# A change to a kernel

A Trainium2 kernel in Tile. Each change is traced through the code before it is run; then its result is given, and at the end why.

## The kernel

This version passes the check below. Parts that the changes do not touch are left out, as marked.

~~~python
from contextlib import ExitStack
import concourse.bass as bass
import concourse.tile as tile
from concourse import mybir
from concourse.masks import make_identity
from concourse._compat import with_exitstack
F32 = mybir.dt.float32
BF16 = mybir.dt.bfloat16
AF = mybir.ActivationFunctionType
ALU = mybir.AluOpType
AX = mybir.AxisListType
HEADS = 8
DH = 64
EPS = 1e-5
FMAX = 3.4028234663852886e38
RND = 12582912.0
GROUP = 4
CAPS = (192,) * 8 + (128,) * 8
F16 = mybir.dt.float16
F8 = mybir.dt.float8e4
def order_batches(ctx, tc, sh, mask, x, context):
    nc = tc.nc
    P = 128
    B, J = mask.shape
    S = x.shape[1]
    NJ = 6
    TJ = J // NJ
    const = sh.const
    sel = ctx.enter_context(tc.tile_pool(name="sel", bufs=1))
    ps = ctx.enter_context(tc.tile_pool(name="ps_sel", bufs=1, space=bass.MemoryType.PSUM))
    m8 = sel.tile([B, J], mask.dtype, name="m8")
    nc.sync.dma_start(m8, mask)
    m = sel.tile([B, J], F16, name="m")
    def numbers(tile, pattern, base, step):
        nc.gpsimd.iota(
            tile, pattern=pattern, base=base, channel_multiplier=step, allow_small_or_imprecise_dtypes=True
        )
    number = sel.tile([B, 1], F32, name="number")
    numbers(number, [[0, 1]], 0, 1)
    across = sel.tile([B, B], F32, name="across")
    numbers(across, [[1, B]], 0, 0)
    number_of = sel.tile([B, P], F16, name="number_of")
    numbers(number_of, [[0, P]], 0, 1)
    spread_no = sel.tile([P, 4, 8], F32, name="spread_no")
    start = sel.tile([P, B], F32, name="start")
    numbers(start, [[-S, B]], 0, 0)
    at = sel.tile([P, 4, 8], F32, name="at_token")
    numbers(at, [[7 * P, 4], [P, 8]], 0, 1)
    def spread(dst, src, first, second):
        by4 = src.rearrange("p (g s) -> p g s", s=4)
        first.tensor_copy(
            dst.rearrange("p g (s two) -> p g s two", two=2), by4.unsqueeze(3).to_broadcast([P, 4, 4, 2])
        )
        first.tensor_copy(dst[96:128, :, 1:2], by4[96:128, :, 1:2])
        first.tensor_copy(dst[64:128, :, 3:4], by4[64:128, :, 2:3])
        second.tensor_copy(dst[32:64, :, 5:6], by4[32:64, :, 3:4])
        second.tensor_copy(dst[64:128, :, 5:6], by4[64:128, :, 3:4])
    sh.place = const.tile([P, 192], BF16, name="place")
    sh.place_f = const.tile([P, 320], BF16, name="place_f")
    spread(spread_no, start, nc.gpsimd, nc.gpsimd)
    nc.gpsimd.tensor_tensor(at, at, spread_no, ALU.add)
    tri = sel.tile([TJ, TJ], BF16, name="tri")
    nc.gpsimd.memset(tri, 1.0)
    nc.gpsimd.affine_select(
        out=tri, in_=tri, compare_op=ALU.is_ge, fill=0.0, base=0, pattern=[[1, TJ]], channel_multiplier=-1
    )
    sh.one = one = const.tile([TJ, TJ], BF16, name="one")
    nc.gpsimd.memset(one, 1.0)
    cap = sel.tile([1, B], F32, name="cap")
    nc.gpsimd.memset(cap[:, :8], CAPS[0] + 0.5)
    nc.gpsimd.memset(cap[:, 8:], CAPS[8] + 0.5)
    kept = sel.tile([B, 1], F32, name="kept_of")
    nc.vector.tensor_reduce(kept, m8, AX.X, ALU.add)
    nc.scalar.copy(m, m8)
    numbers(sh.place, [[1, 192]], 0, 0)
    numbers(sh.place_f[:, :192], [[1, 192]], 0, 0)
    numbers(sh.place_f[:, 192:], [[1, P]], 0, 0)
    key = sel.tile([B, 1], F32, name="key")
    nc.vector.scalar_tensor_tensor(key, kept, float(B), number, ALU.mult, ALU.add)
    diag = sel.tile([B, B], F32, name="diag")
    keyed = nc.vector.tensor_scalar(diag, sh.ident[:B, :B], key, None, ALU.mult).ins
    pk = ps.tile([B, B], F32, name="pk")
    nc.tensor.matmul(pk, lhsT=sh.ones[:B, :B], rhs=diag, start=True, stop=True)
    above = sel.tile([B, B], F32, name="above")
    nc.vector.tensor_scalar(above, pk, key, None, ALU.is_gt)
    rank = sel.tile([B, 1], F32, name="rank")
    nc.vector.tensor_reduce(rank, above, AX.X, ALU.add)
    perm = sel.tile([B, B], F16, name="perm")
    nc.vector.tensor_scalar(perm, across, rank, None, ALU.is_equal)
    kept_bc = sel.tile([B, P], F16, name="kept_bc")
    with tc.issue_after(keyed):
        nc.vector.tensor_scalar(kept_bc, sh.ones[:B, :], kept, None, ALU.mult)
        nc.vector.tensor_copy(sh.ident16, sh.ident)
    po = ps.tile([P, 2, B], F32, name="po")
    nc.tensor.matmul(po[:, 0, :], lhsT=kept_bc, rhs=perm, start=True, stop=True)
    nc.tensor.matmul(po[:, 1, :], lhsT=number_of, rhs=perm, start=True, stop=True)
    pm = ps.tile([P, NJ, B], F32, name="pm")
    for n in range(NJ):
        nc.tensor.matmul(pm[:TJ, n, :], lhsT=m[:, n * TJ : (n + 1) * TJ], rhs=perm, start=True, stop=True)
    mT = sel.tile([TJ, NJ, B], BF16, name="mT")
    nc.scalar.copy(mT, pm[:TJ])
    pc = ps.tile([P, NJ, B], F32, name="pc")
    nc.tensor.matmul(pc[:TJ], lhsT=tri, rhs=mT, start=True, stop=False)
    for k in range(1, NJ):
        nc.tensor.matmul(pc[:TJ, k:, :], lhsT=one, rhs=mT[:, : NJ - k, :], start=False, stop=(k == NJ - 1))
    sh.upto = const.tile([TJ, NJ, B], F32, name="upto")
    nc.scalar.copy(sh.upto, pc[:TJ])
    sh.slots = const.tile([P, 2, B], F32, name="slots")
    nc.vector.tensor_copy(sh.slots, po)
    odd = sel.tile([1, 2, B], F32, name="odd")
    nc.vector.tensor_tensor(odd[:, 0, :], sh.slots[0:1, 0, :], cap, ALU.is_gt)
    nc.vector.tensor_scalar(odd[:, 1, :], sh.slots[0:1, 0, :], 0.5, None, ALU.is_lt)
    odds = sel.tile([1, 1], F32, name="odds")
    nc.vector.tensor_reduce(odds, odd, AX.XY, ALU.add)
    n_odd = const.tile([1, 1], mybir.dt.int32, name="n_odd")
    nc.vector.tensor_copy(n_odd, odds)
    sh.first = const.tile([P, B], F32, name="first")
    nc.scalar.activation(sh.first, sh.slots[:, 1, :], AF.Copy, scale=float(J))
    where = sel.tile([P, 4, 8], F32, name="where")
    spread(where, sh.slots[:, 1, :], nc.vector, nc.gpsimd)
    sh.token = const.tile([P, 4, 8], mybir.dt.int32, name="token")
    nc.vector.scalar_tensor_tensor(
        sh.token.rearrange("p g t -> p (g t)"),
        where.rearrange("p g t -> p (g t)"),
        float(S),
        at.rearrange("p g t -> p (g t)"),
        ALU.mult,
        ALU.add,
    )
    sh.n_odd = nc.values_load(n_odd[0:1, 0:1], min_val=0, max_val=2 * B)
class Shared:
    pass
@with_exitstack
def flamingo_gated_kernel(
    ctx: ExitStack,
    tc: tile.TileContext,
    x: bass.AP,
    context: bass.AP,
    mask: bass.AP,
    g_xattn: bass.AP,
    g_ffn: bass.AP,
    w_q: bass.AP,
    w_k: bass.AP,
    w_v: bass.AP,
    w_o: bass.AP,
    b_o: bass.AP,
    w1: bass.AP,
    b1: bass.AP,
    w2: bass.AP,
    b2: bass.AP,
    out: bass.AP,
):
    nc = tc.nc
    P = 128
    D = x.shape[2]
    C = context.shape[2]
    FF = w1.shape[0]
    ND, NC, NF = D // P, C // P, FF // P
    sh = Shared()
    sh.FF, sh.D = FF, D
    sh.const = const = ctx.enter_context(tc.tile_pool(name="const", bufs=1))
    sh.w1_dram, sh.w2_dram = w1, w2
    sh.ident = const.tile([P, P], F32, name="ident")
    sh.ident16 = const.tile([P, P], BF16, name="ident16")
    sh.ones = const.tile([P, P], F32, name="ones")
    sh.mhalf = const.tile([P, 2], F32, name="mhalf")
    sh.wk = const.tile([P, NC, D], F32, name="wk_sb")
    sh.wv = const.tile([P, NC, D], F32, name="wv_sb")
    sh.wq = const.tile([P, ND, D], F32, name="wq_sb")
    sh.wo = const.tile([P, ND, D], F32, name="wo_sb")
    sh.w1T = const.tile([P, ND, FF], F8, name="w1T")
    sh.w2T = const.tile([P, NF, D], F8, name="w2T")
    sh.bo = const.tile([P, D], F32, name="bo_bc")
    sh.b1 = const.tile([P, FF], F32, name="b1_bc")
    sh.b2 = const.tile([P, D], F32, name="b2_bc")
    sh.tgates = const.tile([P, 2], F32, name="tgates")
    gates = const.tile([P, 2], F32, name="gates")
    nc.gpsimd.memset(sh.ones, 1.0)
    make_identity(nc, sh.ident)
    with ExitStack() as stage:
        order_batches(stage, tc, sh, mask, x, context)
    nc.gpsimd.memset(sh.mhalf, -0.5)
    nc.sync.dma_start(sh.wq, w_q.rearrange("(c p) i -> p c i", p=P))
# ... lines 184 to 187 left out
    nc.scalar.activation(sh.tgates, gates, AF.Tanh)
    def late_loads(crossed):
        nc.sync.dma_start(sh.bo, b_o.partition_broadcast(P))
        nc.sync.dma_start(sh.b2, b2.partition_broadcast(P))
        by = w_o.rearrange("(c p) i -> p c i", p=P)
        if crossed:
            h = P // 2
            nc.sync.dma_start(sh.wo[:, 0:2, :], by[:, 0:2, :])
            nc.sync.dma_start(sh.wo[:h, 2:4, :], by[h:, 2:4, :])
            nc.sync.dma_start(sh.wo[h:, 2:4, :], by[:h, 2:4, :])
        else:
            nc.sync.dma_start(sh.wo, by)
        nc.sync.dma_start(sh.b1, b1.partition_broadcast(P))
    with tc.If(sh.n_odd == 0) as few:
        with ExitStack() as stage:
            compact_path(stage, tc, sh, x, context, out, late_loads)
    with few.Else():
        with ExitStack() as stage:
            late_loads(False)
            dense_path(stage, tc, sh, x, context, mask, out)
def ternary_weights(tc, sh, gen, evict):
    nc = tc.nc
    P = 128
    FF, D = sh.FF, sh.D
    w1, w2, w1T, w2T, ones, ident16, const = sh.w1_dram, sh.w2_dram, sh.w1T, sh.w2T, sh.ones, sh.ident16, sh.const
    inv_sw = []
    with tc.tile_pool(name="prep", bufs=2) as prep:
        NPC = 4
        W = FF * D // P // NPC
        for wi, wsrc in enumerate((w1, w2)):
            raws = []
            sums = const.tile([P, NPC], F32, name=f"wsums_{wi}")
            for k in range(NPC):
                raw = prep.tile([P, W], F32, tag="raw", name=f"raw_{wi}_{k}", bufs=6)
                rows = wsrc.shape[0] // NPC
                nc.sync.dma_start(
                    raw.rearrange("p (a d) -> p a d", d=wsrc.shape[1]),
                    wsrc[k * rows : (k + 1) * rows, :].rearrange("(a p) d -> p a d", p=P),
                )
                nc.vector.tensor_reduce(
                    sums[:, k : k + 1], raw, AX.X, ALU.add, apply_absolute_value=True
                )
                raws.append(raw)
            tot = const.tile([P, 1], F32, name=f"wtot_{wi}")
            nc.vector.tensor_reduce(tot, sums, AX.X, ALU.add)
            pt = gen([P, 1], F32, f"wtotp_{wi}")
            nc.tensor.matmul(pt, lhsT=ones, rhs=tot, start=True, stop=True)
            mean = const.tile([P, 1], F32, name=f"wmean_{wi}")
            nc.vector.tensor_scalar(mean, pt, 1.0 / (FF * D), 1e-5, ALU.mult, ALU.max)
            sw = const.tile([P, 1], F32, name=f"sw_{wi}")
            nc.vector.reciprocal(sw, mean)
            isw = const.tile([P, 1], F32, name=f"isw_{wi}")
            nc.vector.reciprocal(isw, sw)
            inv_sw.append(isw)
            for k in range(NPC):
                raw = raws[k]
                nc.vector.tensor_scalar(raw, raw, sw, -1.0, ALU.mult, ALU.max)
                nc.vector.tensor_scalar(raw, raw, 1.0, RND, ALU.min, ALU.add)
                wq16 = prep.tile([P, W], BF16, tag="wq16", name=f"wq16_{wi}_{k}")
                nc.scalar.activation(wq16, raw, AF.Copy, bias=-RND)
                if wi == 0:
                    for half in range(2):
# ... lines 250 to 257 left out
                        )
                else:
                    for half in range(2):
                        pt = gen([P, 8, P], BF16, f"w2p_{k}_{half}")
# ... lines 262 to 266 left out
def dense_path(ctx, tc, sh, x, context, mask, out):
    nc = tc.nc
    P = 128
    B, S, D = x.shape
    _, J, C = context.shape
    FF = sh.FF
    NQ = 2
    TQ = S // NQ
    NJ = 6
    TJ = J // NJ
    JH = J // 2
    ND = D // P
    NC = C // P
    NF = FF // P
    NP = HEADS // 2
    NB = 512
# ... lines 283 to 286 left out
    pa = ctx.enter_context(tc.tile_pool(name="pa", bufs=1))
    ps_sim = ctx.enter_context(tc.tile_pool(name="ps_sim", bufs=2, space=bass.MemoryType.PSUM))
    ps_gen = ctx.enter_context(tc.tile_pool(name="ps_gen", bufs=3, space=bass.MemoryType.PSUM))
    ps_av = ctx.enter_context(tc.tile_pool(name="ps_av", bufs=1, space=bass.MemoryType.PSUM))
    turn = [0]
    def evict(dst, src):
        turn[0] += 1
        kind = {"saturate": False} if dst.dtype == F8 else {}
        if turn[0] % 2:
            nc.vector.tensor_copy(dst, src, **kind)
        else:
            nc.scalar.copy(dst, src, **kind)
    def gen(shape, dtype, name):
        return ps_gen.tile(shape, dtype, tag="gen", name=name)
    def load_context(b):
        ctx_sb = pa.tile([TJ, NJ, C], F32, tag="ctx", name=f"ctx_{b}")
        nc.sync.dma_start(ctx_sb, context[b].rearrange("(n p) c -> p n c", p=TJ))
        return ctx_sb
    ctx0 = load_context(0)
    live = {}
    def steps_context(b, ctx_sb=None):
        st = live.setdefault(b, {})
        def load():
            st["ctx"] = ctx_sb if ctx_sb is not None else load_context(b)
            st["ctxT"] = pa.tile([P, NC, J], F32, tag="ctxT", name=f"ctxT_{b}")
            st["kT"] = pa.tile([P, NP, J], F32, tag="kv", name=f"kT_{b}", bufs=3)
        def trans(c, h):
            pt = gen([P, JH], F32, f"ctxp_{b}_{c}_{h}")
            for n in range(3):
                nc.tensor.transpose(
                    pt[:, n * TJ : (n + 1) * TJ],
                    st["ctx"][:, 3 * h + n, c * P : (c + 1) * P],
                    ident[:TJ, :TJ],
                )
            evict(st["ctxT"][:, c, h * JH : (h + 1) * JH], pt)
        def keys(p, h):
            pk = gen([P, JH], F32, f"kp_{b}_{p}_{h}")
            for c in range(NC):
                nc.tensor.matmul(
                    pk,
                    lhsT=wk_sb[:, c, p * P : (p + 1) * P],
                    rhs=st["ctxT"][:, c, h * JH : (h + 1) * JH],
                    start=(c == 0),
                    stop=(c == NC - 1),
                )
            evict(st["kT"][:, p, h * JH : (h + 1) * JH], pk)
# ... lines 333 to 336 left out
    def values(b):
        st = live[b]
        v_sb = pa.tile([TJ, NJ, D], F32, tag="kv", name=f"v_{b}", bufs=3)
# ... lines 340 to 355 left out
    pb = ctx.enter_context(tc.tile_pool(name="pb", bufs=1))
    def small(name, n=1):
        return pb.tile([TQ, n], F32, tag=f"s{n}", name=name, bufs=24 if n == 1 else 4)
    def rsqrt_into(dst, src, scale):
        nc.gpsimd.tensor_scalar(dst, src, scale, EPS, ALU.mult, ALU.add)
        nc.gpsimd.tensor_tensor(dst, dst, mhalf[:TQ, 0:1], ALU.pow)
    def layernorm(dst, src, name):
        stats = small(f"bs_{name}", 6)
        nc.vector.bn_stats(stats, src)
        mv = small(f"mv_{name}", 2)
        nc.vector.bn_aggr(mv, stats)
        rstd = small(f"rs_{name}")
        rsqrt_into(rstd, mv[:, 1:2], 1.0)
        nc.vector.tensor_scalar(dst, src, mv[:, 0:1], rstd, ALU.subtract, ALU.mult)
    def row(name):
        return pb.tile([TQ, D], F32, tag="row", name=name, bufs=4)
    def steps_query(b):
        st = live.setdefault(b, {})
        def load():
            st["y"] = []
            for q in range(NQ):
                y = pb.tile([TQ, D], F32, tag="y", name=f"y_{b}_{q}", bufs=2 * GROUP + 2)
                nc.sync.dma_start(y, x[b, q * TQ : (q + 1) * TQ, :])
                st["y"].append(y)
            mb = pb.tile([TQ, J], F32, tag="mask", name=f"mask_{b}", bufs=2)
            nc.gpsimd.dma_start(mb, mask[b].partition_broadcast(TQ))
            nc.gpsimd.tensor_scalar(mb, mb, -1.0, FMAX, ALU.add, ALU.mult)
            st["mask"] = mb
            st["qT"] = pb.tile([P, NP, S], F32, tag="qT", name=f"qT_{b}", bufs=2)
            st["xn"] = []
        def norm(q):
            xn = row(f"xn_{b}_{q}")
            layernorm(xn, st["y"][q], f"x_{b}_{q}")
            st["xn"].append(xn)
        def trans(q):
            if q == 0:
                st["xnT"] = pb.tile([P, ND, S], F32, tag="xnT", name=f"xnT_{b}", bufs=1)
            pt = gen([P, ND, TQ], F32, f"xnp_{b}_{q}")
            for d in range(ND):
                nc.tensor.transpose(
                    pt[:, d, :], st["xn"][q][:, d * P : (d + 1) * P], ident[:TQ, :TQ]
                )
            evict(st["xnT"][:, :, q * TQ : (q + 1) * TQ], pt)
        def query(p):
            pq = gen([P, S], F32, f"qp_{b}_{p}")
            for d in range(ND):
                nc.tensor.matmul(
                    pq,
                    lhsT=wq_sb[:, d, p * P : (p + 1) * P],
                    rhs=st["xnT"][:, d, :],
                    start=(d == 0),
                    stop=(d == ND - 1),
                )
            nc.scalar.mul(st["qT"][:, p, :], pq, DH**-0.5)
# ... lines 410 to 414 left out
    def scores(b, q, p):
        st = live[b]
        sims = [
            ps_sim.tile([TQ, 2, NB], F32, tag="sim", name=f"sim_{b}_{q}_{p}_{j}") for j in range(2)
# ... lines 419 to 428 left out
        if p == 0:
            st["sum", q] = pb.tile([TQ, HEADS], F32, tag="sum", name=f"sum_{b}_{q}", bufs=3)
        probs = []
        for j in range(2):
            pr = pb.tile([TQ, J], F32, tag="p", name=f"p_{b}_{q}_{p}_{j}", bufs=4)
# ... lines 434 to 450 left out
    def weighted(b, q, p, probs):
        st = live[b]
        pT = []
        for g in range(3):
            pt = gen([TJ, 4, TQ], F32, f"ptp_{b}_{q}_{p}_{g}")
            for i in range(4):
                j, n = divmod(4 * g + i, NJ)
                nc.tensor.transpose(
                    pt[:, i, :], probs[j][:, n * TJ : (n + 1) * TJ], ident[:TQ, :TQ]
                )
            t = pb.tile([TJ, 4, TQ], F32, tag="pT", name=f"pT_{b}_{q}_{p}_{g}", bufs=4)
            evict(t, pt)
            pT.append(t)
        if p == 0:
            st["av", q] = ps_av.tile([TQ, D], F32, tag="av", name=f"av_{b}_{q}")
        for j in range(2):
            h = 2 * p + j
            for n in range(NJ):
                g, i = divmod(NJ * j + n, 4)
                nc.tensor.matmul(
                    st["av", q][:, h * DH : (h + 1) * DH],
                    lhsT=pT[g][:, i, :],
                    rhs=st["v"][:, n, h * DH : (h + 1) * DH],
                    start=(n == 0),
                    stop=(n == NJ - 1),
                )
        if p == NP - 1:
            rec = pb.tile([TQ, HEADS], F32, tag="sum", name=f"rec_{b}_{q}", bufs=3)
            nc.vector.reciprocal(rec, st["sum", q])
            xo = row(f"xo_{b}_{q}")
            nc.vector.tensor_tensor(
                xo.rearrange("t (h d) -> t h d", h=HEADS),
                st["av", q].rearrange("t (h d) -> t h d", h=HEADS),
                rec.unsqueeze(2).to_broadcast([TQ, HEADS, DH]),
                ALU.mult,
            )
            st["xo", q] = xo
    def project(b, q):
# ... lines 489 to 494 left out
        xoT = pb.tile([P, ND, TQ], F32, tag="pT", name=f"xoT_{b}_{q}", bufs=4)
# ... lines 496 to 505 left out
    def quant_scales(src, ss, junk, n, isw, name):
# ... lines 507 to 514 left out
        nc.vector.reciprocal(sa, m)
        nc.vector.tensor_scalar(sa, sa, 127.0, None, ALU.mult)
        c = small(f"c_{name}")
        nc.vector.reciprocal(c, sa)
        nc.vector.tensor_scalar(c, c, isw[:TQ], None, ALU.mult)
        return r, sa, c
    def ffn_norm(b, q):
        nm = f"{b}_{q}"
        f = {}
        xn = row(f"fx_{nm}")
        layernorm(xn, live[b]["y"][q], f"f_{nm}")
        xq = pb.tile([TQ, D], BF16, tag="xq", name=f"xq_{nm}", bufs=2)
        r, sa, f["c1"] = quant_scales(xn, small(f"ss1_{nm}"), xq, D, inv_sw[0], f"1_{nm}")
        nc.vector.tensor_scalar(xn, xn, r, sa, ALU.mult, ALU.mult)
        nc.vector.tensor_scalar(xq, xn, RND, -RND, ALU.add, ALU.add)
        f["xq"] = xq
        return f
    def ffn_up(b, q, f):
# ... lines 533 to 536 left out
        xqT = pb.tile([P, ND, TQ], BF16, tag="xqT", name=f"xqT_{nm}", bufs=2)
        evict(xqT, pt)
        h = pa.tile([TQ, FF], F32, tag="kv", name=f"h_{nm}", bufs=3)
        for g in range(FF // (2 * NB)):
            ph = ps_sim.tile([TQ, 2, NB], F32, tag="sim", name=f"hp_{nm}_{g}")
# ... lines 542 to 556 left out
        hq = pb.tile([TQ, FF], BF16, tag="hq", name=f"hq_{nm}", bufs=2)
# ... lines 558 to 562 left out
    def ffn_down(b, q, f):
        nm = f"{b}_{q}"
        hqT = pb.tile([P, NF, TQ], BF16, tag="hqT", name=f"hqT_{nm}", bufs=1)
        for g in range(NF // 8):
            pt = gen([P, 8, TQ], BF16, f"hqp_{nm}_{g}")
            for i in range(8):
                at = (8 * g + i) * P
                nc.tensor.transpose(pt[:, i, :], f["hq"][:, at : at + P], ident16[:TQ, :TQ])
            evict(hqT[:, 8 * g : 8 * g + 8, :], pt)
        po = gen([TQ, D], F32, f"fp_{nm}")
        for k in range(NF):
            nc.tensor.matmul(
                po, lhsT=hqT[:, k, :], rhs=w2T[:, k, :], start=(k == 0), stop=(k == NF - 1)
            )
        o = row(f"fo_{nm}")
        nc.vector.scalar_tensor_tensor(o, po, f["c2"], b2_bc, ALU.mult, ALU.add)
        nc.vector.scalar_tensor_tensor(o, o, tgates[:, 1:2], live[b]["y"][q], ALU.mult, ALU.add)
        nc.sync.dma_start(out[b, q * TQ : (q + 1) * TQ, :], o)
    for step in steps_query(0):
        step()
    NU = NQ * NP
    for g0 in range(0, B, GROUP):
        batches = range(g0, g0 + GROUP)
        units = [(b, q, p) for b in batches for q in range(NQ) for p in range(NP)]
        probs = scores(*units[0])
        todo = []
        late = []
        for i, (b, q, p) in enumerate(units):
            if q == 0 and p == 0:
                if "v" not in live[b]:
                    values(b)
                todo = steps_context(b + 1) + steps_query(b + 1) if b + 1 < B else []
            u = q * NP + p
            n = -(-len(todo) // (NU - u))
            for step in todo[:n]:
                step()
            todo = todo[n:]
            after = scores(*units[i + 1]) if i + 1 < len(units) else None
            while late:
                project(*late.pop())
            weighted(b, q, p, probs)
            if p == NP - 1:
                late.append((b, q))
            probs = after
        while late:
            project(*late.pop())
        tiles = [(b, q) for b in batches for q in range(NQ)]
        f = {0: ffn_norm(*tiles[0])}
        for t in range(len(tiles) + 1):
            if t + 1 < len(tiles):
                f[t + 1] = ffn_norm(*tiles[t + 1])
            if t < len(tiles):
                ffn_up(*tiles[t], f[t])
            if t > 0:
                ffn_down(*tiles[t - 1], f.pop(t - 1))
        for b in batches:
            del live[b]
def compact_path(ctx, tc, sh, x, context, out, late_loads):
    nc = tc.nc
    P = 128
    B, S, D = x.shape
    _, J, C = context.shape
    FF = sh.FF
    NQ = 2
    TQ = S // NQ
    NJ = 6
    TJ = J // NJ
    ND = D // P
    NC = C // P
    NF = FF // P
    NP = HEADS // 2
    NB = 512
    NTOK = B * S // P
    RING = 4 * S
    I32 = mybir.dt.int32
    I16 = mybir.dt.int16
    ident, ident16 = sh.ident, sh.ident16
    w1T, w2T = sh.w1T, sh.w2T
    pa = ctx.enter_context(tc.tile_pool(name="pa", bufs=1))
    ps_sim = ctx.enter_context(tc.tile_pool(name="ps_sim", bufs=2, space=bass.MemoryType.PSUM))
    ps_gen = ctx.enter_context(tc.tile_pool(name="ps_gen", bufs=4, space=bass.MemoryType.PSUM))
    load = {"v": 0.0, "s": 0.0}
    latest = {}
    def evict(dst, src, cols):
        kind = {"saturate": False} if dst.dtype == F8 else {}
        v, s = 80 + 1.2 * cols, 90 + 1.0 * cols
        if load["v"] + v <= load["s"] + s:
            load["v"] += v
            latest["v"] = nc.vector.tensor_copy(dst, src, **kind).ins
        else:
            load["s"] += s
            latest["s"] = nc.scalar.copy(dst, src, **kind).ins
    def gen(shape, dtype, name):
        return ps_gen.tile(shape, dtype, tag="gen", name=name)
    def wide(shape, dtype, name):
        return ps_sim.tile(shape, dtype, tag="sim", name=name)
    def numbers(tile, pattern, base, step):
        nc.gpsimd.iota(
            tile, pattern=pattern, base=base, channel_multiplier=step, allow_small_or_imprecise_dtypes=True
        )
    def pow_half(dst):
        nc.gpsimd.tensor_tensor(dst, dst, sh.mhalf[:, : dst.shape[1]], ALU.pow)
    def small(name, n=2):
        return pa.tile([P, n], F32, tag=f"s{n}", name=name, bufs=24 if n == 2 else 6)
    def token(t):
        return sh.token[:, t // 7, t % 7 : t % 7 + 1]
    x_rows = x.rearrange("b s d -> (b s) d")
    out_rows = out.rearrange("b s d -> (b s) d")
    def fetch_x(dst, t):
        nc.gpsimd.indirect_dma_start(
            out=dst,
            out_offset=None,
            in_=x_rows,
            in_offset=bass.IndirectOffsetOnAxis(ap=token(t), axis=0),
            bounds_check=B * S - 1,
            oob_is_err=False,
        )
    live = [{} for _ in range(B + 1)]
    kctx = context.rearrange("b j c -> (b j) c")
    def rows_of(s, t):
        return min(CAPS[s] - t * P, P)
    def select(s):
        st = live[s]
        cap = CAPS[s]
        nt = 2 if cap > P else 1
        ind = pa.tile([TJ, NJ, 192], BF16, tag="ind", name=f"ind_{s}", bufs=1)
        for n in range(NJ):
            nc.vector.tensor_scalar(ind[:, n, :cap], sh.place[:TJ, :cap], sh.upto[:, n, s : s + 1], None, ALU.is_ge)
        load["v"] += 6 * 170
        pi = gen([P, 2], F32, f"pi_{s}")
        for t in range(nt):
            rows = rows_of(s, t)
            for n in range(NJ):
                nc.tensor.matmul(
                    pi[:rows, t : t + 1],
                    lhsT=ind[:, n, t * P : t * P + rows],
                    rhs=sh.one[:, 0:1],
                    start=(n == 0),
                    stop=(n == NJ - 1),
                )
        keys = pa.tile([P, 2], I32, tag="keys", name=f"keys_{s}", bufs=3)
        for t in range(nt):
            rows = rows_of(s, t)
            nc.vector.tensor_scalar(
                keys[:rows, t : t + 1],
                pi[:rows, t : t + 1],
                float(J - 1),
                sh.first[:rows, s : s + 1],
                ALU.min,
                ALU.add,
            )
        st["keys"] = keys
        mb = pa.tile([TQ, 320], F32, tag="mask", name=f"mask_{s}", bufs=1)
        nm = 320 if nt > 1 else P
        nc.vector.tensor_scalar(
            mb[:, :nm], sh.place_f[:TQ, :nm], sh.slots[:TQ, 0, s : s + 1], -FMAX, ALU.is_ge, ALU.mult
        )
        st["mask"] = mb
    def gather(s):
        st = live[s]
        nt = 2 if CAPS[s] > P else 1
        kept = pa.tile([P, 2, C], F32, tag="ctx", name=f"ctx_{s}", bufs=2)
        for t in range(nt):
            rows = rows_of(s, t)
            nc.gpsimd.indirect_dma_start(
                out=kept[:rows, t, :],
                out_offset=None,
                in_=kctx,
                in_offset=bass.IndirectOffsetOnAxis(ap=st["keys"][:rows, t : t + 1], axis=0),
                bounds_check=B * J - 1,
                oob_is_err=False,
            )
        st["ctx"] = kept
    def context_pieces(s):
        st = live[s]
        cap = CAPS[s]
        nt = 2 if cap > P else 1
        def trans(c0, c1):
            if c0 == 0:
                st["ctxT"] = pa.tile([P, NC, 192], F32, tag="ctxT", name=f"ctxT_{s}", bufs=1)
                st["kT"] = pa.tile([P, NP, 320], F32, tag="kT", name=f"kT_{s}", bufs=2)
                st["v"] = pa.tile([P, D], F32, tag="v", name=f"v_{s}", bufs=2)
            pt = gen([P, c1 - c0, cap], F32, f"ctxp_{s}_{c0}")
            for c in range(c0, c1):
                for t in range(nt):
                    rows = rows_of(s, t)
                    nc.tensor.transpose(
                        pt[:, c - c0, t * P : t * P + rows],
                        st["ctx"][:rows, t, c * P : (c + 1) * P],
                        ident[:rows, :rows],
                    )
            evict(st["ctxT"][:, c0:c1, :cap], pt, (c1 - c0) * cap)
        def keys(p0):
            pk = gen([P, 2, cap], F32, f"kp_{s}_{p0}")
            for p in (p0, p0 + 1):
# ... lines 758 to 768 left out
        def values():
            pv = gen([P, D], F32, f"vp_{s}")
            for c in range(NC):
                nc.tensor.matmul(
                    pv, lhsT=st["ctxT"][:, c, :P], rhs=sh.wv[:, c, :], start=(c == 0), stop=(c == NC - 1)
                )
            evict(st["v"], pv, D)
        def values_rest():
            pv = gen([P, NP, DH], F32, f"vr_{s}")
            for c in range(NC):
                by = sh.wv[:, c, :].rearrange("p (i j d) -> p i j d", j=2, d=DH)
# ... lines 780 to 787 left out
            st["v_rest"] = pa.tile([P, NP, DH], F32, tag="v_rest", name=f"v_rest_{s}", bufs=2)
            evict(st["v_rest"], pv, D // 2)
        pieces = [(0.5 * nt, lambda: trans(0, 2)), (0.3 * nt, lambda: trans(2, 3))]
        pieces += [(0.01 * cap, lambda p=p: keys(p)) for p in (0, 2)]
        pieces.append((1.5, values))
        if nt > 1:
            pieces.append((0.8, values_rest))
        return pieces
    normed = {}
    def fetch(i):
        xp = pa.tile([P, 2, D], F32, tag="x", name=f"x_{i}", bufs=3)
        for k in range(2):
            fetch_x(xp[:, k, :], 2 * i + k)
        normed[i] = xp
    def norm(i, ks=(0, 1)):
        xp = normed[i]
        name = f"x{i}_{ks[0]}"
        part = slice(ks[0], ks[-1] + 1)
        mv = small(f"mv_{name}", 4).rearrange("p (k n) -> p k n", k=2)
        for k in ks:
            st = small(f"bs_{name}_{k}", 6)
            nc.vector.bn_stats(st, xp[:, k, :])
            nc.vector.bn_aggr(mv[:, k, :], st)
            load["v"] += 850
        rstd = small(f"rs_{name}")
        nc.gpsimd.tensor_scalar(rstd[:, part], mv[:, part, 1], 1.0, EPS, ALU.mult, ALU.add)
        pow_half(rstd[:, part])
        less = small(f"ls_{name}")
        nc.gpsimd.tensor_scalar(less[:, part], mv[:, part, 0], -1.0, 0.0, ALU.mult, ALU.add)
        for k in ks:
            nc.gpsimd.tensor_scalar(
                xp[:, k, :], xp[:, k, :], less[:, k : k + 1], rstd[:, k : k + 1], ALU.add, ALU.mult
            )
    def norm_first(k):
        xp = normed[0]
        st = small(f"bs_x0_{k}", 6)
        nc.vector.bn_stats(st, xp[:, k, :])
        mv = small(f"mv_x0_{k}", 4)
        nc.vector.bn_aggr(mv[:, :2], st)
        rstd = small(f"rs_x0_{k}")
        nc.vector.tensor_scalar(rstd[:, :1], mv[:, 1:2], EPS, None, ALU.add)
        power = nc.gpsimd.tensor_tensor(rstd[:, :1], rstd[:, :1], sh.mhalf[:, :1], ALU.pow)
        nc.vector.tensor_scalar(xp[:, k, :], xp[:, k, :], mv[:, 0:1], rstd[:, :1], ALU.subtract, ALU.mult)
        return power.ins
    def slot_xnT(s):
        if "xnT" not in live[s]:
            live[s]["xnT"] = pa.tile([P, ND, S], F32, tag="xnT", name=f"xnT_{s}", bufs=2)
        return live[s]["xnT"]
    def turn(t):
        pt = gen([P, ND, P], F32, f"xnp_{t}")
        for d in range(ND):
            nc.tensor.transpose(pt[:, d, :], normed[t // 2][:, t % 2, d * P : (d + 1) * P], ident)
        a = t * P
# ... lines 841 to 849 left out
    def query_pieces(s):
        st = live[s]
        def query(p):
            if p == 0:
                st["qT"] = pa.tile([P, NP, S], F32, tag="qT", name=f"qT_{s}", bufs=2)
# ... lines 855 to 868 left out
    def tiles_of(s):
        return range(-(-s * S // P), -(-(s + 1) * S // P))
    def norm_pieces(s):
        pieces = []
        for t in tiles_of(s):
            if t % 2 == 0:
                pieces.append((0.0, lambda t=t: norm(t // 2)))
                if t // 2 + 2 < NTOK // 2:
                    pieces.append((0.0, lambda t=t: fetch(t // 2 + 2)))
        return pieces
    UNITS = [(q, u) for u in range(2) for q in range(NQ)]
    def scores(s, n):
# ... lines 881 to 883 left out
        sim = wide([TQ, 2, 2, 256], F32, f"sim_{s}_{n}")
        begin = P if cap > P else 0
        for i in range(2):
            p = 2 * u + i
# ... lines 888 to 895 left out
        probs = pa.tile([TQ, 4, 192], F32, tag="p", name=f"p_{s}_{n}", bufs=3)
        total = small(f"sum_{s}_{n}", 4)
        for i in range(2):
            for j in range(2):
                h = 2 * i + j
                nmax = pa.tile([TQ, 1], F32, tag="nm", name=f"nm_{s}_{n}_{h}", bufs=12)
                nc.vector.tensor_tensor_reduce(
                    out=probs[:, h, :cap],
                    in0=sim[:, j, i, :cap],
                    in1=st["mask"][:, j * begin : j * begin + cap],
                    scale=-(DH**-0.5),
                    scalar=FMAX,
# ... lines 908 to 930 left out
    def turn_probs(s, n):
# ... lines 932 to 935 left out
        if n == 0:
            st["pT"] = pa.tile([P, 12, S], F32, tag="pT", name=f"pT_{s}", bufs=1)
        pt = gen([P, 4, TQ], F32, f"ptp_{s}_{n}")
        for h in range(4):
            c = CAPS[s] - P if h % 2 else 0
            nc.tensor.transpose(pt[:, h, :], probs[:, h, c : c + P], ident[:TQ, :TQ])
        evict(st["pT"][:, 4 * u : 4 * u + 4, cols], pt, 4 * TQ)
        if CAPS[s] > P:
            pt = gen([P, 2, TQ], F32, f"ptr_{s}_{n}")
            for i in range(2):
                c = 2 * i * 192 + P
                nc.tensor.transpose(
                    pt[:, i, :], probs.rearrange("t h k -> t (h k)")[:, c : c + P], ident[:TQ, :TQ]
                )
            evict(st["pT"][:, 8 + 2 * u : 10 + 2 * u, cols], pt, 2 * TQ)
    xoT = pa.tile([P, NP, RING], F32, name="xoT")
    def weighted(s):
        st = live[s]
        rest = CAPS[s] > P
        av = wide([P, 2, NB], F32, f"av_{s}")
        by = av[:, :, : 2 * S].rearrange("p a (i q) -> p a i q", i=2)
        for a in range(2):
            for i in range(2):
                p = 2 * a + i
                for j in range(2):
                    rows = slice((a ^ j) * DH, ((a ^ j) + 1) * DH)
                    nc.tensor.matmul(
                        by[rows, a, i, :],
                        lhsT=st["v"][:, (2 * p + j) * DH : (2 * p + j + 1) * DH],
                        rhs=st["pT"][:, 2 * p + j, :],
                        start=(i == 0),
                        stop=(not rest and i == 1),
                    )
        if rest:
            for i in range(2):
                for a in range(2):
                    p = 2 * a + i
                    for j in range(2):
                        keys = slice(j * DH, (j + 1) * DH)
                        rows = slice((a ^ j) * DH, ((a ^ j) + 1) * DH)
                        nc.tensor.matmul(
                            by[rows, a, i, :],
                            lhsT=st["v_rest"][keys, p, :],
                            rhs=st["pT"][keys, 8 + p, :],
                            start=False,
                            stop=(i == 1),
                        )
        at = (s % 4) * S
        for a in range(2):
            evict(xoT[:, 2 * a : 2 * a + 2, at : at + S], by[:, a], 2 * S)
    def attention_pieces(s):
        a = 4.0 if CAPS[s] > P else 2.6
        t = 0.8 if CAPS[s] > P else 0.5
        c = 1.4 if CAPS[s] > P else 1.0
        def both(n):
            scores(s, n)
            scores(s, n + 1)
        def wait():
            pass
# ... lines 995 to 1002 left out
    def residual(i):
        f = pairs[i] = {}
        f["y"] = y = late["rows"].tile([P, 2, D], F32, tag="y", name=f"y_{i}", bufs=3)
        for k in range(2):
            fetch_x(y[:, k, :], 2 * i + k)
        for k in range(2):
            nc.gpsimd.tensor_tensor(y[:, k, :], y[:, k, :], sh.bo, ALU.add)
    def project(i, k):
        y = pairs[i]["y"]
        at = (2 * i + k) * P % RING
        po = gen([P, D], F32, f"op_{i}_{k}")
        for d in range(ND):
            nc.tensor.matmul(
                po, lhsT=xoT[:, d, at : at + P], rhs=sh.wo[:, d, :], start=(d == 0), stop=(d == ND - 1)
            )
        nc.vector.scalar_tensor_tensor(y[:, k, :], po, sh.tgates[:, 0:1], y[:, k, :], ALU.mult, ALU.add)
        load["v"] += 700
    def quantiser(amax, part, least, name):
        k = small(f"k_{name}")
        nc.vector.tensor_scalar(k[:, part], amax[:, part], least, 1.0 / 127.0, ALU.max, ALU.mult)
        nc.vector.reciprocal(k[:, part], k[:, part])
        load["v"] += 300
        return k
    def unquantiser(amax, r, part, isw, name):
        c = small(f"c_{name}")
        nc.gpsimd.tensor_tensor(c[:, part], amax[:, part], r[:, part], ALU.mult)
        nc.gpsimd.tensor_scalar(c[:, part], c[:, part], 1e-5, None, ALU.max)
        nc.gpsimd.tensor_scalar(c[:, part], c[:, part], isw, None, ALU.mult)
        return c
    def normalise(i, ks=(0, 1)):
# ... lines 1033 to 1035 left out
        part = slice(ks[0], ks[-1] + 1)
        mv = small(f"mv_y{name}", 4).rearrange("p (k n) -> p k n", k=2)
        if ks[0] == 0:
            f["fx"] = late["rows"].tile([P, 2, D], F32, tag="hq", name=f"fx_{i}", bufs=3)
            f["xq"] = pa.tile([P, 2, D], BF16, tag="xq", name=f"xq_{i}", bufs=3)
            f["xqT"] = pa.tile([P, 2 * ND, P], BF16, tag="xq", name=f"xqT_{i}", bufs=3)
        fx, xq, xqT = f["fx"], f["xq"], f["xqT"]
        for k in ks:
            st = small(f"bs_y{name}_{k}", 6)
            nc.vector.bn_stats(st, y[:, k, :])
            nc.vector.bn_aggr(mv[:, k, :], st)
            nc.vector.tensor_scalar(fx[:, k, :], y[:, k, :], mv[:, k, 0:1], None, ALU.subtract)
        amax = small(f"a1_{name}")
        nc.vector.tensor_reduce(amax[:, part], fx[:, part, :], AX.X, ALU.max, apply_absolute_value=True)
        scale = quantiser(amax, part, 1e-5 * EPS, f"1_{name}")
        for k in ks:
            nc.vector.tensor_scalar(xq.bitcast(I16)[:, k, :], fx[:, k, :], scale[:, k : k + 1], None, ALU.mult)
        nc.vector.tensor_copy(xq[:, part, :], xq.bitcast(I16)[:, part, :])
        nc.sync.dma_start_transpose(
# ... lines 1055 to 1064 left out
    def up(i, k, g):
        f = pairs[i]
        if g == 0:
            f["h", k] = pa.tile([P, FF], F32, tag="h", name=f"h_{i}_{k}", bufs=2)
# ... lines 1069 to 1085 left out
    def gelu(i, ks=(0, 1)):
# ... lines 1087 to 1093 left out
        for k in ks:
# ... lines 1095 to 1097 left out
            hq = late["rows"].tile([P, FF], BF16, tag="hq", name=f"hq_{i}_{k}", bufs=3)
            nc.vector.tensor_scalar(hq.bitcast(I16), h, scale[:, k : k + 1], None, ALU.mult)
            nc.vector.tensor_copy(hq, hq.bitcast(I16))
            f["hqT", k] = hqT = late["rows"].tile([P, NF, P], BF16, tag="hqT", name=f"hqT_{i}_{k}", bufs=2)
# ... lines 1102 to 1130 left out
    NPAIR = NTOK // 2
    def up_pieces(i):
        p = []
        for k in range(2):
            p += [(1.8, lambda g=g, k=k: up(i, k, g)) for g in range(2)]
            p.append((0.0, lambda k=k: gelu(i, (k,))))
        return p
    def down_pieces(i):
        return [(3.5, lambda k=k: down(i, k)) for k in range(2)]
    def project_pieces(i):
        p = [(1.8, lambda k=k: project(i, k)) for k in range(2)]
        return p + [(0.0, lambda: normalise(i))]
    W = 1024
    NPC = FF * D // P // W
    sh.isw = [None, None]
    raws = {}
    weight_sums = []
    def load_weights(wi, c):
        raws[wi, c] = raw = late["raw"].tile([P, W], F32, tag="raw", name=f"raw_{wi}_{c}", bufs=NPC)
        if wi == 0 and c == 0:
            nc.scalar.copy(raw[0:1, 0:1], live[0]["ctx"][0:1, 0, 0:1])
        if wi == 0:
            return nc.sync.dma_start(
                raw.rearrange("p (a d) -> p a d", d=D),
                sh.w1_dram[c * 2 * P : (c + 1) * 2 * P, :].rearrange("(a p) d -> p a d", p=P),
            ).ins
        at = c % 2 * W
        return nc.sync.dma_start(raw, sh.w2_dram[c // 2 * P : (c // 2 + 1) * P, at : at + W]).ins
    def sum_weights(wi, c):
        if c == 0:
            weight_sums.append(pa.tile([P, NPC], F32, name=f"wsums_{wi}"))
        if c == 1:
            late["junk"] = pa.tile([P, FF], F32, tag="h", name=f"junk_{wi}", bufs=2)
        raw = raws[wi, c]
        if c % (2 + 2 * wi) == 0:
            nc.vector.tensor_reduce(
                weight_sums[wi][:, c : c + 1], raw, AX.X, ALU.add, apply_absolute_value=True
            )
        else:
            nc.scalar.activation(late["junk"][:, :W], raw, AF.Abs, accum_out=weight_sums[wi][:, c : c + 1])
    weight_scale = [None, None]
    def scale_weights(wi):
        tot = small(f"wtot_{wi}")
# ... lines 1174 to 1178 left out
        sw = pa.tile([P, 1], F32, name=f"sw_{wi}")
        nc.vector.reciprocal(sw, mean[:, 0:1])
        isw = pa.tile([P, 1], F32, name=f"isw_{wi}")
        nc.vector.reciprocal(isw, sw)
        if wi == 0:
            nc.vector.tensor_scalar(isw, isw, 1.0 / 127.0, None, ALU.mult)
        else:
            nc.vector.tensor_scalar(isw, isw, sh.tgates[:, 1:2], 1.0 / 127.0, ALU.mult, ALU.mult)
        weight_scale[wi] = sw
        sh.isw[wi] = isw
    quantised = {}
    def round_weights(wi, c):
        raw = raws.pop((wi, c))
        quantised[wi, c] = w16 = pa.tile([P, W], BF16, tag="xq", name=f"w16_{wi}_{c}", bufs=3)
        nc.vector.tensor_scalar(raw.bitcast(I32), raw, weight_scale[wi], None, ALU.mult)
        nc.vector.tensor_scalar(w16, raw.bitcast(I32), 1.0, -1.0, ALU.min, ALU.max)
        load["v"] += 1400
    def turn_weights(wi, c):
        w16 = quantised.pop((wi, c))
        pt = gen([P, 8, P], BF16, f"wp_{wi}_{c}")
        if wi == 0:
# ... lines 1200 to 1203 left out
            evict(w1T[:, :, c * 2 * P : (c + 1) * 2 * P], pt.rearrange("p (d a) f -> p d (a f)", d=ND), 8 * P)
        else:
            for f in range(8):
                nc.tensor.transpose(pt[:, f, :], w16[:, f * P : (f + 1) * P], ident16)
# ... lines 1208 to 1237 left out
    def weave(a, b):
        outl = []
        ia = ib = 0
        while ia < len(a) or ib < len(b):
            if ib >= len(b) or (ia < len(a) and ia * len(b) <= ib * len(a)):
                outl.append(a[ia])
                ia += 1
            else:
                outl.append(b[ib])
                ib += 1
        return outl
    fetch(0)
    select(0)
    gather(0)
    select(1)
    norm_first(0)
    with tc.issue_after(norm_first(1)):
        fetch(1)
        gather(1)
        fetch(2)
    late["stage"] = ExitStack()
    late["raw"] = late["stage"].enter_context(tc.tile_pool(name="raw", bufs=1))
    with tc.issue_after(load_weights(0, 0)):
        for c in range(1, NPC):
            load_weights(0, c)
    queries, keys_values = query_pieces(0), context_pieces(0)
    for _, piece in keys_values[:2] + queries[:2]:
        piece()
    for _, piece in queries[2:3] + keys_values[2:3]:
        piece()
    with ExitStack() as behind:
        for instruction in latest.values():
            behind.enter_context(tc.issue_after(instruction))
        scores(0, 0)
        scores(0, 1)
        for _, piece in queries[3:] + keys_values[3:]:
# ... lines 1274 to 1277 left out
        for _, piece in norm_pieces(1):
            piece()
        select(2)
        held = [sh.wo[0:1, 0, 0:1], sh.wo[0:1, 2, 0:1], sh.wo[P // 2 : P // 2 + 1, 2, 0:1]]
        for dst in held + [sh.bo[0:1, 0:1], sh.b1[0:1, 0:1], sh.b2[0:1, 0:1]]:
            nc.scalar.copy(dst, weight_sums[0][0:1, NPC - 1 : NPC])
    late_loads(True)
    projected = raised = lowered = 0
    for s in range(B):
        other = norm_pieces(s + 2) if s + 2 < B else []
        if s + 2 < B:
            other.append((0.0, lambda s=s: gather(s + 2)))
        if s + 3 < B:
            other.append((0.0, lambda s=s: select(s + 3)))
        if s + 1 < B:
            other += weave(context_pieces(s + 1), query_pieces(s + 1))
        flow = []
        if s < 2:
            flow = weight_pieces(s)
        else:
            complete = 256 * (projected + 1) <= S * s
            if projected == 0:
                nc.gpsimd.tensor_scalar(sh.bo, sh.bo, sh.tgates[:, 0:1], None, ALU.mult)
                nc.gpsimd.tensor_scalar(sh.b2, sh.b2, sh.tgates[:, 1:2], None, ALU.mult)
            if complete:
                flow.append((0.0, lambda i=projected: residual(i)))
            if raised < projected:
                flow += up_pieces(raised)
# ... lines 1306 to 1313 left out
        if s == 1:
            late["stage"].close()
            late["rows"] = ctx.enter_context(tc.tile_pool(name="rows", bufs=1))
        if s + 1 < B:
# ... lines 1318 to 1325 left out
    for _, piece in up_pieces(i - 1):
        piece()
    for _, piece in weave(up_pieces(i), downs[:2]) + downs[2:]:
        piece()
_INS = [
# ... lines 1331 to 1334 left out
_OUTS = [((16, 224, 512), "float32")]
def kernel(**inputs):
    import numpy as _np
    import concourse.bacc as _bacc
    import concourse.tile as _tile
    from concourse import mybir as _mybir
    from concourse.bass_utils import run_bass_kernel_spmd as _run
    nc = _bacc.Bacc("TRN2", target_bir_lowering=False, num_devices=1)
    arrays, args = {}, []
    for name in _INS:
        a = _np.ascontiguousarray(inputs[name])
        arrays[f"in_{name}_dram"] = a
        args.append(nc.dram_tensor(f"in_{name}_dram", a.shape, _mybir.dt.from_np(a.dtype), kind="ExternalInput").ap())
    for i, (shape, dtype) in enumerate(_OUTS):
        dt = _mybir.dt.from_np(_np.dtype(dtype))
        args.append(nc.dram_tensor(f"out_{i}_dram", shape, dt, kind="ExternalOutput").ap())
    with _tile.TileContext(nc) as tc:
        flamingo_gated_kernel(tc, *args)
    r = _run(nc, [arrays], core_ids=[0])
# ... lines 1354 to 1356 left out
~~~

## The check

Each version is built for the chip and then run in the instruction-level simulator with its race detector on. The run must end, and the outputs must be finite and agree with the reference within bounds. A version can fail by a data race, a semaphore race, a deadlock, NaN or inf, wrong values, a read of memory that it has not written, or a refusal by the build. The simulator fills memory that was never written with NaN and refuses most reads of bytes that still belong to an earlier tile. Tile gives a tile its slot at its first write; tiles of one tag take their slots in the order in which the code first writes them, while other ready work may be reordered; a deadlock over slots is found when the kernel is built. The race detector takes semaphore waits and drains, with what follows from them, as order. Queue order serves between TensorE's matmuls and transposes, except in the row-tile case below; on another engine it does not order a compute instruction's write after an earlier compute instruction's read, whatever the distance. It also counts as data races, when nothing orders them, two engines on one PSUM bank and 32-partition quadrant, reads included; two matmuls from different row tiles of one tiling mode into one bank and quadrant; and two Pool instructions in which different Q7 cores both read or both write the same 16 partitions, the cores being counted from each operand's start partition. A wait on an engine's compute instruction covers its earlier compute instructions. Most reads of SBUF or PSUM bytes last written under another tensor's name are refused, padding included.

## Change 1, to the kernel above

~~~diff
--- before.py
+++ after.py
@@ -127,7 +127,7 @@
         ALU.mult,
         ALU.add,
     )
-    sh.n_odd = nc.values_load(n_odd[0:1, 0:1], min_val=0, max_val=2 * B)
+    sh.n_odd = n_odd
 class Shared:
     pass
 @with_exitstack
@@ -198,9 +198,14 @@
         else:
             nc.sync.dma_start(sh.wo, by)
         nc.sync.dma_start(sh.b1, b1.partition_broadcast(P))
-    with tc.If(sh.n_odd == 0) as few:
+    stages = []
+    compact = compact_path(ctx, tc, sh, x, context, out, late_loads, stages)
+    next(compact)
+    n_odd = nc.values_load(sh.n_odd[0:1, 0:1], min_val=0, max_val=2 * x.shape[0])
+    with tc.If(n_odd == 0) as few:
         with ExitStack() as stage:
-            compact_path(stage, tc, sh, x, context, out, late_loads)
+            stages.append(stage)
+            next(compact, None)
     with few.Else():
         with ExitStack() as stage:
             late_loads(False)
@@ -617,7 +622,7 @@
                 ffn_down(*tiles[t - 1], f.pop(t - 1))
         for b in batches:
             del live[b]
-def compact_path(ctx, tc, sh, x, context, out, late_loads):
+def compact_path(ctx, tc, sh, x, context, out, late_loads, stages):
     nc = tc.nc
     P = 128
     B, S, D = x.shape
@@ -638,9 +643,12 @@
     I16 = mybir.dt.int16
     ident, ident16 = sh.ident, sh.ident16
     w1T, w2T = sh.w1T, sh.w2T
-    pa = ctx.enter_context(tc.tile_pool(name="pa", bufs=1))
-    ps_sim = ctx.enter_context(tc.tile_pool(name="ps_sim", bufs=2, space=bass.MemoryType.PSUM))
-    ps_gen = ctx.enter_context(tc.tile_pool(name="ps_gen", bufs=4, space=bass.MemoryType.PSUM))
+    across = ctx.enter_context(tc.tile_pool(name="across", bufs=1))
+    xoT = across.tile([P, NP, RING], F32, name="xoT")
+    early = xoT.rearrange("p n k -> p (n k)")
+    first = ExitStack()
+    pa = first.enter_context(tc.tile_pool(name="first", bufs=1))
+    ps_gen = first.enter_context(tc.tile_pool(name="ps_first", bufs=1, space=bass.MemoryType.PSUM))
     load = {"v": 0.0, "s": 0.0}
     latest = {}
     def evict(dst, src, cols):
@@ -712,7 +720,10 @@
                 ALU.add,
             )
         st["keys"] = keys
-        mb = pa.tile([TQ, 320], F32, tag="mask", name=f"mask_{s}", bufs=1)
+        if s:
+            mb = pa.tile([TQ, 320], F32, tag="mask", name=f"mask_{s}", bufs=1)
+        else:
+            mb = early[:TQ, 2 * D + 2 * C : 2 * D + 2 * C + 320]
         nm = 320 if nt > 1 else P
         nc.vector.tensor_scalar(
             mb[:, :nm], sh.place_f[:TQ, :nm], sh.slots[:TQ, 0, s : s + 1], -FMAX, ALU.is_ge, ALU.mult
@@ -721,7 +732,10 @@
     def gather(s):
         st = live[s]
         nt = 2 if CAPS[s] > P else 1
-        kept = pa.tile([P, 2, C], F32, tag="ctx", name=f"ctx_{s}", bufs=2)
+        if s:
+            kept = pa.tile([P, 2, C], F32, tag="ctx", name=f"ctx_{s}", bufs=2)
+        else:
+            kept = early[:, 2 * D : 2 * D + 2 * C].rearrange("p (t c) -> p t c", t=2)
         for t in range(nt):
             rows = rows_of(s, t)
             nc.gpsimd.indirect_dma_start(
@@ -795,7 +809,10 @@
         return pieces
     normed = {}
     def fetch(i):
-        xp = pa.tile([P, 2, D], F32, tag="x", name=f"x_{i}", bufs=3)
+        if i:
+            xp = pa.tile([P, 2, D], F32, tag="x", name=f"x_{i}", bufs=3)
+        else:
+            xp = early[:, : 2 * D].rearrange("p (k d) -> p k d", k=2)
         for k in range(2):
             fetch_x(xp[:, k, :], 2 * i + k)
         normed[i] = xp
@@ -827,8 +844,8 @@
         rstd = small(f"rs_x0_{k}")
         nc.vector.tensor_scalar(rstd[:, :1], mv[:, 1:2], EPS, None, ALU.add)
         power = nc.gpsimd.tensor_tensor(rstd[:, :1], rstd[:, :1], sh.mhalf[:, :1], ALU.pow)
-        nc.vector.tensor_scalar(xp[:, k, :], xp[:, k, :], mv[:, 0:1], rstd[:, :1], ALU.subtract, ALU.mult)
-        return power.ins
+        last = nc.vector.tensor_scalar(xp[:, k, :], xp[:, k, :], mv[:, 0:1], rstd[:, :1], ALU.subtract, ALU.mult)
+        return power.ins, last.ins
     def slot_xnT(s):
         if "xnT" not in live[s]:
             live[s]["xnT"] = pa.tile([P, ND, S], F32, tag="xnT", name=f"xnT_{s}", bufs=2)
@@ -948,7 +965,6 @@
                     pt[:, i, :], probs.rearrange("t h k -> t (h k)")[:, c : c + P], ident[:TQ, :TQ]
                 )
             evict(st["pT"][:, 8 + 2 * u : 10 + 2 * u, cols], pt, 2 * TQ)
-    xoT = pa.tile([P, NP, RING], F32, name="xoT")
     def weighted(s):
         st = live[s]
         rest = CAPS[s] > P
@@ -1249,9 +1265,17 @@
     fetch(0)
     select(0)
     gather(0)
+    _, normed_first = norm_first(0)
+    with tc.issue_after(normed_first):
+        norm_first(1)
+    first.close()
+    yield
+    ctx = stages[0]
+    pa = ctx.enter_context(tc.tile_pool(name="pa", bufs=1))
+    ps_sim = ctx.enter_context(tc.tile_pool(name="ps_sim", bufs=2, space=bass.MemoryType.PSUM))
+    ps_gen = ctx.enter_context(tc.tile_pool(name="ps_gen", bufs=4, space=bass.MemoryType.PSUM))
     select(1)
-    norm_first(0)
-    with tc.issue_after(norm_first(1)):
+    with ExitStack():
         fetch(1)
         gather(1)
         fetch(2)
~~~

### Trace

1. The hunks, in order.
- H1: `sh.n_odd` becomes the int32 tile `n_odd` in pool `const`; the `values_load` leaves `order_batches`.
- H2: `compact_path` becomes a generator; its first part is traced before the `tc.If`, then `values_load`, then the rest inside the If.
- H3: new parameter `stages`.
- H4: new SBUF pool `across` on the kernel's `ctx` with `xoT` [128, 4, 896] F32 and the flat view `early`; `pa` and `ps_gen` first name pools `first` (SBUF) and `ps_first` (PSUM, bufs=1).
- H5: `mask_0` becomes columns of `early`.
- H6: `ctx_0` becomes columns of `early`.
- H7: `x_0` becomes columns of `early`.
- H8: `norm_first` also returns its last VectorE instruction.
- H9: the old allocation of `xoT` in `pa` goes.
- H10: `fetch(0)`, `select(0)`, `gather(0)`, `norm_first(0)`, `norm_first(1)` run before `yield`; `first.close()`; `pa`, `ps_sim`, `ps_gen` are reopened; one `issue_after` becomes an empty `ExitStack`.

2. Sizes. `_OUTS` gives B=16, S=224, D=512. `trans(0, 2)` and `trans(2, 3)` give NC=3, so C=384. RING = 896 and `early` has 4×896 = 3584 columns. `x_0` takes 0 to 1023, `ctx_0` takes 1024 to 1791 (2C = 768), `mask_0` takes 1792 to 2111. The three ranges are disjoint and in bounds. In `xoT` terms: p=0 is 0–895, p=1 is 896–1791, p=2 is 1792–2687.

3. H1/H2. `n_odd` is written by `nc.vector.tensor_copy(n_odd, odds)` and lives in `const`, which outlasts the `stage` of `order_batches`. `max_val=2 * x.shape[0]` is 32, equal to the old `2 * B`. The load reads a written tile.

4. Do tiles of pool `first` get read after `first.close()`? `ind_0`, `pi_0` and `keys_0` are used by `select(0)` and `gather(0)` only, both before the yield. `bs_x0_k`, `mv_x0_k`, `rs_x0_k` end inside `norm_first`. What survives is `live[0]["mask"]`, `live[0]["ctx"]` and `normed[0]`, all views of `xoT`. `gen`, `wide`, `small` and `select` are closures over `pa`, `ps_gen`, `ps_sim`, and pick up the rebound pools after the yield; `wide` is not called before it. `late["rows"] = ctx.enter_context(...)` uses the rebound `ctx = stages[0]`, appended before the second `next`.

5. Inputs of the early part. `sh.token`, `sh.upto`, `sh.place`, `sh.place_f`, `sh.first`, `sh.slots`, `sh.one` are `const` tiles written in `order_batches`; `sh.mhalf` is set by `nc.gpsimd.memset(sh.mhalf, -0.5)` above the new `next(compact)`. `ps_first` has one slot and holds only `pi_0`, so no slot wait arises. If the dense branch were taken, the early gathers stay in range: keys are capped by `float(J - 1)` plus `sh.first`.

6. Do the aliases get overwritten too soon? `weighted(0)` has `at = 0` and writes `xoT[:, 0:2, 0:224]` and `xoT[:, 2:4, 0:224]`: flat 0–223, 896–1119, 1792–2015, 2688–2911. These hit `x_0`, the start of `ctx_0`, and `mask_0`.
- `ctx_0` is read by `trans` of `context_pieces(0)` and by the one-element copy in `load_weights(0, 0)`, both before the `for s` loop.
- `mask_0` is read by `scores(0, n)`; `weighted(0)` needs `pT` from all four units, so all four reads come first in program order.
- `x_0` holds token tiles 0 and 1. `tiles_of(0)` = range(0, 2), `tiles_of(1)` = range(2, 4), so both tiles are turned for slot 0; tile 1 (tokens 128–255) straddles into slot 1, which is what `slot_xnT` with two buffers serves. The calls of `turn` are in the left-out part of `query_pieces`, and the order inside `attention_pieces` is left out too.
All accesses carry the one name `xoT`, so Tile tracks each write after the earlier reads and places the waits.

7. Unwritten or stale reads in `xoT`. `gather(0)` writes rows 0–127 of t=0 and rows 0–63 of t=1 (`rows_of(0, 1)` = 64); `trans` reads `st["ctx"][:rows, t, ...]`, the same rows. The mask is written on `[:112, :320]` and read at columns 0–191 and 128–319. `project(0, 0)` reads ring columns 0–127 and `project(0, 1)` 128–255; `complete = 256 * (projected + 1) <= S * s` first holds at s=2 (256 ≤ 448), after `weighted(0)` and `weighted(1)` have filled 0–447. For the last pair, tile 27 reads 3456 % 896 = 768 to 895, written by `weighted(15)` at 672–895. No leftover x or context reaches `project`.

8. H10, ordering. The removed `issue_after` gave queue order only; the data dependences of `fetch(1)`, `gather(1)`, `fetch(2)` remain with Tile, and they are DMAs into fresh tiles. The new `issue_after(normed_first)` points backwards in program order on VectorE, so it forms no cycle. The two Pool `pow` instructions read `sh.mhalf` from partition 0, each core its own 16 partitions. Tag counts fall: `x`, `ctx`, `mask`, `keys` each lose their first tile, so slot pressure does not rise.

9. PSUM space. `ps_first` is closed before the If. The compact branch uses 2×2 + 4 = 8 banks and the dense branch 2×2 + 3 + 1 = 8, as before.

10. SBUF, compact branch. `xoT` (14,336 bytes) moves from `pa` to `across`; the total is unchanged.

11. SBUF, dense branch. `across` stays open through the Else, so it gains 14,336 bytes. J is not printed; NJ=6, JH ≤ 512 and TJ ≤ 128 bound it, and caps of 192/128 point to a J such as 576 (TJ=96), taken here; `OUTS` does not fix it. FF is 2048 by `W = 1024`, `2 * P` rows of 512 and two groups of `2 * NB`.
`const` per partition: ident 512, ident16 256, ones 512, wk 6144, wv 6144, wq 8192, wo 8192, w1T 8192, w2T 8192, bo 2048, b1 8192, b2 2048, place 384, place_f 640, one 192, upto 384, slots 128, first 64, token 128, and about 15 small tiles at 32 = 480: about 61,000.
`pa`: ctx 6×384×4 = 9216; ctxT 3×576×4 = 6912; kv is max(kT 9216, v 6×512×4 = 12,288, h 8192) × 3 = 36,864. Sum 52,992.
`pb`: row 4×2048 = 8192; y 10×2048 = 20,480; mask 2×2304 = 4608; qT 2×3584 = 7168; xnT 3584; p 4×2304 = 9216; pT 4×1792 = 7168; xq 2048; xqT 1792; hq 8192; hqT 3584; small and sum tiles about 1,150. Sum about 77,180.
Total about 191,200; with `xoT`, about 205,500. The Trainium skill, SBUF — State Buffer, gives about 208 KiB usable after the descriptor scratch, 212,992 bytes. The margin is about 7,400 bytes.

12. The `prep` phase of the dense branch. `raw` is W = 2048 columns, 8192 bytes × 6 = 49,152, `wq16` 4096 × 2 = 8192; 57,344 in all. It closes before `pb` opens. With `const`, `pa` and `across`: 61,000 + 52,992 + 57,344 + 14,336 = 185,672, which fits. Tiles in left-out lines of `scores`, `project` and `ffn_up` could narrow step 11's margin; J = 600 would add under 1,000 bytes, and J of 768 would not have fitted kv and p with this margin, which cannot be settled from the printed lines.

13. Weighing. No printed line shows a certain fault. The possible ones, in order of being met: a refusal for SBUF space in the dense branch, where step 11 leaves about 7 KiB at J=576; then an overwrite of `x_0` by `weighted(0)` before a left-out `turn`. The riskiest new access is `evict(xoT[:, 2 * a : 2 * a + 2, at : at + S], ...)` over the aliased x, context and mask of slot 0; it is closed by `early = xoT.rearrange("p n k -> p (n k)")`, which keeps one tile name so that the write waits on the earlier reads. The forecast is a pass.

Verdict before the run: it passes the check (chance of passing: 66 in 100).

### Result

The version passed the check.

## Why change 1 passed

A near version deadlocked:

~~~text
DeadlockException: Deadlock detected!
Tile mask_1_252 (needed by I-253, InstTensorScalarPtr from kernel.py::722) is waiting for a slot of tag 'mask' of pool 'pr' (bufs=1); all of that tag's slots are held by mask_0_220.
If the tiles on a line above must be live at the same time, raise bufs= for their tag or give some of them another tag.
  line 1364, in kernel: with _tile.TileContext(nc) as tc:
~~~

From that version to this one (the hunks that bear on the fault; 6 others are left out):

~~~diff
--- before.py
+++ after.py
@@ -644,7 +644,10 @@
     ident, ident16 = sh.ident, sh.ident16
     w1T, w2T = sh.w1T, sh.w2T
-    pr = ctx.enter_context(tc.tile_pool(name="pr", bufs=1))
+    across = ctx.enter_context(tc.tile_pool(name="across", bufs=1))
+    xoT = across.tile([P, NP, RING], F32, name="xoT")
+    early = xoT.rearrange("p n k -> p (n k)")
     first = ExitStack()
-    ps_gen = first.enter_context(tc.tile_pool(name="ps_first", bufs=2, space=bass.MemoryType.PSUM))
+    pa = first.enter_context(tc.tile_pool(name="first", bufs=1))
+    ps_gen = first.enter_context(tc.tile_pool(name="ps_first", bufs=1, space=bass.MemoryType.PSUM))
     load = {"v": 0.0, "s": 0.0}
     latest = {}
@@ -718,5 +721,8 @@
             )
         st["keys"] = keys
-        mb = pr.tile([TQ, 320], F32, tag="mask", name=f"mask_{s}", bufs=1)
+        if s:
+            mb = pa.tile([TQ, 320], F32, tag="mask", name=f"mask_{s}", bufs=1)
+        else:
+            mb = early[:TQ, 2 * D + 2 * C : 2 * D + 2 * C + 320]
         nm = 320 if nt > 1 else P
         nc.vector.tensor_scalar(
@@ -1254,5 +1266,4 @@
     select(0)
     gather(0)
-    select(1)
     _, normed_first = norm_first(0)
     with tc.issue_after(normed_first):
@@ -1264,5 +1275,5 @@
     ps_sim = ctx.enter_context(tc.tile_pool(name="ps_sim", bufs=2, space=bass.MemoryType.PSUM))
     ps_gen = ctx.enter_context(tc.tile_pool(name="ps_gen", bufs=4, space=bass.MemoryType.PSUM))
-    xoT = pa.tile([P, NP, RING], F32, name="xoT")
+    select(1)
     with ExitStack():
         fetch(1)
~~~

The weakest place is the new boundary at `yield`. Tile schedules a `tc.If` body as one unit, so an instruction traced before the If, on which the body depends, cannot wait for a slot that only readers inside it release. The rule comes from Tile's scheduling and the message.

In the near version `select(1)` stood before `yield`, and both masks came from `pr.tile(..., tag="mask", bufs=1)`. I-253, the write of `mask_1_252`, needed the one slot, held by `mask_0_220`. The readers of that mask are `scores(0, n)`, inside the If. The build found the cycle and gave no program.

The original kernel also calls `select(1)` early with `bufs=1`. There the write and `scores(0, n)` share one block, so the write waits while other work goes ahead.

Two lines break the cycle here. `select(1)` now follows `yield`, and `mb = early[:TQ, 2 * D + 2 * C : 2 * D + 2 * C + 320]` takes slot 0's mask out of the tag, so `mask_1` finds the slot free. Whether either line suffices alone is not run.

The alias keeps the one tile name `xoT`, so Tile orders the writes of `weighted(0)` after the mask's reads.

On a chip. No chip run of this version is shown, and a pass in the simulator leaves that open.

The trace in hindsight. Steps 4 and 6 decided it: all that outlives `first.close()` and is read again is a view of `xoT`. No step tested a slot wait across the If; step 8 touched it only with "Tag counts fall", and the place of `select(1)` went unexamined.

Step 12 is false in "J of 768 would not have fitted kv and p": `kT` would be 12,288 bytes, equal to `v`, so `kv` does not grow; total growth is 6,976 bytes, under the margin of about 7,400.

Step 11 guessed J=576. Steps 6 (`turn`, `attention_pieces`) and 12 (`prep` closing before `pb`) rested on left-out lines. The result settles both open doubts: the dense branch fits, and the check found no early overwrite of `x_0`.

To carry over. When work is hoisted ahead of a `tc.If`, list each tag first written before the branch and check that it needs no slot whose holder is read inside the branch, above all for `bufs=1` tags.
